# A change to a kernel

A Trainium2 kernel in raw Bass. Each change is traced through the code before it is run; then its result is given, and at the end why.

## The inputs

From the reference program:

~~~python
kernel_name = 'mk_prb_d1_jaxref_r8_69f707'
~~~

The reference program's inputs, by name, type and shape:

~~~text
L0_attn_x: float32 [16, 256, 128]
L0_attn_W: float32 [128, 128]
L0_attn_b: float32 [128]
L0_ffn_gate_w: float32 [8, 128]
L0_ffn_expert_bias: float32 [8]
L0_ffn_w_up: float32 [8, 176, 128]
L0_ffn_w_down: float32 [8, 128, 176]
L0_ffn_shared_w_up: float32 [176, 128]
L0_ffn_shared_w_down: float32 [128, 176]
~~~

## The kernel

This version passes the check below.

~~~python
from contextlib import ExitStack
import concourse.bass as bass
from concourse import mybir
ALU = mybir.AluOpType
ACT = mybir.ActivationFunctionType
F32 = mybir.dt.float32
BF16 = mybir.dt.bfloat16
I32 = mybir.dt.int32
U32 = mybir.dt.uint32
P = 128
D = 128
S = 256
E = 8
HID = 176
TAIL = HID - P
NH = E * HID
KT = NH // P
Q = 2
TILES = 4
CH = TILES * P
LN_EPS = 1e-5
ATT_EPS = 1e-7
W_AT, GATE_AT, B_AT, EB_AT, EARLY = 0, D, D + 32, D + 33, D + 33 + E
SUP_AT, SDOWN_AT, STAIL_AT, LATE = 0, 192, 192 + D, 192 + D + 2 * D
def moe_attention_kernel(nc, x, early, late, up, down, out):
    NCH = x.shape[0]
    with ExitStack() as ctx:
        def sb(name, shape, dt=F32):
            return ctx.enter_context(nc.sbuf_tensor(name, shape, dt))
        def ps(name, shape, dt=F32):
            return ctx.enter_context(nc.psum_tensor(name, shape, dt))
        def sem(name):
            return ctx.enter_context(nc.semaphore(name))
        early_sb = sb("early_sb", [P, EARLY])
        late_sb = sb("late_sb", [P, LATE])
        up_raw = sb("up_raw", [P, NH])
        down_raw = sb("down_raw", [P, KT, D])
        upT = sb("upT", [P, NH], BF16)
        downT = sb("downT", [P, KT, D], BF16)
        W_sb = early_sb[:, W_AT:W_AT + D]
        gateT = early_sb[:, GATE_AT:GATE_AT + 32]
        b_sb = early_sb[:, B_AT:B_AT + 1]
        ebias = early_sb[:, EB_AT:EB_AT + E]
        supT = late_sb[:, SUP_AT:SUP_AT + 192]
        sdown_main = late_sb[:, SDOWN_AT:SDOWN_AT + D]
        sdown_tail = late_sb[:, STAIL_AT:STAIL_AT + 2 * D]
        ident = sb("ident", [P, P])
        dist_i = sb("dist_i", [P, 3 * P], I32)
        dist = sb("dist", [P, 3 * P])
        inv_dist = sb("inv_dist", [P, 3 * P])
        decay = sb("decay", [P, 4 * P])
        iota_i = sb("iota_i", [P, E], I32)
        iota_e = sb("iota_e", [P, E])
        minus_half = sb("minus_half", [P, TILES])
        x_sb = sb("x_sb", [P, NCH, TILES, D])
        stats = sb("stats", [P, TILES, 6])
        meanvar = sb("meanvar", [P, 2, TILES, 2])
        var_eps = sb("var_eps", [P, TILES])
        rstd = sb("rstd", [P, 2, TILES])
        xn = sb("xn", [P, NCH, TILES, D + 2])
        xnT = sb("xnT", [P, 4, CH])
        xnTb = sb("xnTb", [P, 4, CH], BF16)
        projT = sb("projT", [P, 2, CH])
        weighted = sb("weighted", [P, 2, Q, 2 * S])
        probs = sb("probs", [P, 2, Q, 2 * S])
        rowsum = sb("rowsum", [P, Q, 2])
        rownorm = sb("rownorm", [P, Q, 2])
        resid = sb("resid", [P, 2, TILES, D])
        final = sb("final", [P, NCH, TILES, D])
        expneg = sb("expneg", [P, P])
        onep = sb("onep", [P, TILES, E])
        scores = sb("scores", [P, TILES, E])
        biased = sb("biased", [P, TILES, E])
        top8 = sb("top8", [P, TILES, E])
        top8_at = sb("top8_at", [P, TILES, E], U32)
        match = sb("match", [P, 2, TILES, E])
        chosen = sb("chosen", [P, TILES, E])
        gates = sb("gates", [P, 2, TILES, E])
        gated = sb("gated", [P, TILES, NH], BF16)
        hidden = sb("hidden", [P, TILES, NH], BF16)
        hiddenT = sb("hiddenT", [P, 2, TILES, KT, P], BF16)
        srelu = sb("srelu", [P, 2, CH + S])
        shidden = sb("shidden", [P, 2, CH + S])
        h_ps = ps("h_ps", [P, 3 * CH])
        dots_ps = [ps(f"dots{q}", [P, CH]) for q in range(Q)]
        small = ps("small", [P, CH])
        side = ps("side", [P, CH])
        out_ps = ps("out_ps", [P, CH])
        x_loaded = [sem(f"x_loaded{c}") for c in range(NCH)]
        early_loaded, late_loaded = sem("early_loaded"), sem("late_loaded")
        up_loaded, down_loaded = sem("up_loaded"), sem("down_loaded")
        up_cast, down_cast = sem("up_cast"), sem("down_cast")
        ident_step, ident_made = sem("ident_step"), sem("ident_made")
        iotas_made, ones_set, halves_set = sem("iotas_made"), sem("ones_set"), sem("halves_set")
        iota_e_made, decay_step, inverse_made, decay_made = (
            sem("iota_e_made"), sem("decay_step"), sem("inverse_made"), sem("decay_made"))
        stats_step, stats_ready, rstd_step, rstd_ready, xn_ready = (
            sem("stats_step"), sem("stats_ready"), sem("rstd_step"), sem("rstd_ready"), sem("xn_ready"))
        xT_made, xT_taken, xTb_ready = sem("xT_made"), sem("xT_taken"), sem("xTb_ready")
        logits_made, logits_taken = sem("logits_made"), sem("logits_taken")
        expT_made, expT_taken = sem("expT_made"), sem("expT_taken")
        proj_made, proj_taken = sem("proj_made"), sem("proj_taken")
        dots_made, dots_taken = sem("dots_made"), sem("dots_taken")
        tanh_done, exp_done, masked = sem("tanh_done"), sem("exp_done"), sem("masked")
        attn_made, attn_step, attn_taken = sem("attn_made"), sem("attn_step"), sem("attn_taken")
        topk_step, gates_ready = sem("topk_step"), sem("gates_ready")
        h_made, h_taken, squared = sem("h_made"), sem("h_taken"), sem("squared")
        hT_loaded = [[sem(f"hT_loaded{par}{t}") for t in range(TILES)] for par in range(2)]
        sup_made, sup_taken, sup_squared = sem("sup_made"), sem("sup_taken"), sem("sup_squared")
        out_made, final_ready, stored = sem("out_made"), sem("final_ready"), sem("stored")
        def wait(engine, s, value):
            if value > 0:
                engine.wait_ge(s, value)
        def hT_count(c):
            return 16 * (c // 2 + 1)
        block = ctx.enter_context(nc.Block())
        @block.sync
        def _(sp):
            def load_x(c):
                sp.dma_start(x_sb[:, c, :, :].rearrange("p t d -> p (t d)"), x[c, :, :]).then_inc(x_loaded[c], 16)
            def turn(c, t):
                sp.wait_ge(squared, TILES * c + t + 1)
                wait(sp, out_made, TILES * (c - 2) + t + 1)
                sp.dma_start_transpose(hiddenT[:, c % 2, t, :, :], hidden[:, t, :]).then_inc(hT_loaded[c % 2][t], 16)
            def store(c):
                sp.wait_ge(final_ready, c + 1)
                sp.dma_start(out[c, :, :], final[:, c, :, :].rearrange("p t d -> p (t d)")).then_inc(stored, 16)
            load_x(0)
            load_x(1)
            sp.dma_start(late_sb[:, :], late).then_inc(late_loaded, 16)
            for c in range(2, NCH):
                load_x(c)
            for k in range(1, NCH + 2):
                if k - 1 < NCH:
                    turn(k - 1, 0)
                    turn(k - 1, 1)
                    turn(k - 1, 2)
                if k >= 2:
                    store(k - 2)
                if k - 1 < NCH:
                    turn(k - 1, 3)
            sp.wait_ge(stored, 16 * NCH)
        @block.gpsimd
        def _(pool):
            g = nc.gpsimd
            g.memset(minus_half[:, :], -0.5).then_inc(halves_set, 1)
            g.memset(ident[:, :], 0.0).then_inc(ident_step, 1)
            pool.wait_ge(ident_step, 1)
            g.affine_select(out=ident[:, :], in_=ident[:, :], compare_op=ALU.not_equal, fill=1.0, base=0,
                            pattern=[[-1, P]], channel_multiplier=1).then_inc(ident_made, 1)
            g.iota(dist_i[:, 0:2 * P], pattern=[[1, 2 * P]], base=0, channel_multiplier=-1).then_inc(iotas_made, 1)
            g.iota(dist_i[:, 2 * P:3 * P], pattern=[[1, P]], base=-P, channel_multiplier=-1).then_inc(iotas_made, 1)
            g.iota(iota_i[:, :], pattern=[[1, E]], base=0, channel_multiplier=0).then_inc(iotas_made, 1)
            def rsqrt(c):
                wait(pool, rstd_ready, c)
                pool.wait_ge(stats_ready, c + 1)
                g.tensor_scalar(var_eps[:, :], meanvar[:, c % 2, :, 1], LN_EPS, None, ALU.add).then_inc(rstd_step, 1)
                pool.wait_ge(rstd_step, c + 1)
                if c == 0:
                    pool.wait_ge(halves_set, 1)
                wait(pool, xn_ready, TILES * (c - 1))
                g.tensor_tensor(rstd[:, c % 2, :], var_eps[:, :], minus_half[:, :], ALU.pow).then_inc(rstd_ready, 1)
            def finish_decay():
                pool.wait_ge(inverse_made, 1)
                for at in (3, 0):
                    g.affine_select(out=decay[:, at * P:(at + 1) * P], in_=decay[:, 0:P],
                                    compare_op=ALU.not_equal, fill=0.0, base=0, pattern=[[-1, P]],
                                    channel_multiplier=1).then_inc(decay_made, 1)
            def narrow(c):
                pool.wait_ge(xT_taken, c + 1)
                wait(pool, h_made, TILES * (c - 3))
                g.tensor_copy(xnTb[:, c % 4, :], xnT[:, c % 4, :]).then_inc(xTb_ready, 1)
            def mask(c, q):
                pool.wait_ge(exp_done, Q * c + q + 1)
                own = probs[:, c % 2, q, :].rearrange("p (n s) -> p n s", s=P)[:, 0:4:3, :]
                g.affine_select(out=own, in_=own, compare_op=ALU.not_equal, fill=0.0, base=0,
                                pattern=[[0, 2], [-1, P]], channel_multiplier=1).then_inc(masked, 1)
            def square_shared(c, part):
                pool.wait_ge(sup_taken, 2 * c + part + 1)
                wait(pool, out_made, TILES * (c - 1))
                cols = slice(0, CH) if part == 0 else slice(CH, CH + S)
                g.tensor_tensor(shidden[:, c % 2, cols], srelu[:, c % 2, cols], srelu[:, c % 2, cols], ALU.mult
                                ).then_inc(sup_squared, 1)
            def cast_down():
                pool.wait_ge(down_loaded, 16)
                g.tensor_copy(downT[:, :, :], down_raw[:, :, :]).then_inc(down_cast, 1)
            rsqrt(0)
            g.memset(xn[:, :, :, D:D + 2], 1.0).then_inc(ones_set, 1)
            for k in range(0, NCH + 1):
                if k + 1 < NCH:
                    rsqrt(k + 1)
                if k == 0:
                    finish_decay()
                if k < NCH:
                    narrow(k)
                if k >= 1:
                    square_shared(k - 1, 0)
                    square_shared(k - 1, 1)
                if k < NCH:
                    mask(k, 0)
                    mask(k, 1)
                if k == 0:
                    cast_down()
        @block.scalar
        def _(act):
            a = nc.scalar
            act.dma_start(early_sb[:, :], early).then_inc(early_loaded, 16)
            act.dma_start(up_raw[:, :], up).then_inc(up_loaded, 16)
            act.dma_start(down_raw[:, :, :].rearrange("p k d -> p (k d)"), down).then_inc(down_loaded, 16)
            def cast_up():
                act.wait_ge(up_loaded, 16)
                a.activation(upT[:, :], up_raw[:, :], ACT.Copy).then_inc(up_cast, 1)
            def take_xT(c):
                act.wait_ge(xT_made, c + 1)
                wait(act, sup_made, 2 * (c - 3))
                wait(act, dots_made, Q * (c - 3))
                wait(act, xTb_ready, c - 3)
                a.activation(xnT[:, c % 4, :], small[:, :], ACT.Copy).then_inc(xT_taken, 1)
            def exp_logits(c):
                act.wait_ge(logits_made, c + 1)
                wait(act, expT_made, c)
                a.activation(expneg[:, :], small[:, 0:P], ACT.Exp, scale=-1.0).then_inc(logits_taken, 1)
            def take_proj(c):
                act.wait_ge(proj_made, c + 1)
                wait(act, dots_made, Q * (c - 1))
                a.activation(projT[:, c % 2, :], small[:, :], ACT.Identity, bias=b_sb).then_inc(proj_taken, 1)
            def take_tanh(c, q):
                act.wait_ge(dots_taken, Q * c + q + 1)
                a.activation(weighted[:, c % 2, q, :], weighted[:, c % 2, q, :], ACT.Tanh).then_inc(tanh_done, 1)
            def take_exp(c, q):
                act.wait_ge(tanh_done, Q * c + q + 1)
                wait(act, attn_made, Q * (c - 2) + q + 1)
                a.activation(probs[:, c % 2, q, :], weighted[:, c % 2, q, :], ACT.Exp).then_inc(exp_done, 1)
            def relu_shared(c, part):
                act.wait_ge(sup_made, 2 * c + part + 1)
                wait(act, sup_squared, 2 * (c - 1))
                n = CH if part == 0 else S
                a.activation(srelu[:, c % 2, part * CH:part * CH + n], side[:, 0:n], ACT.Relu).then_inc(sup_taken, 1)
            def square(c, t):
                act.wait_ge(h_taken, TILES * c + t + 1)
                if c >= 1:
                    act.wait_ge(hT_loaded[(c - 1) % 2][t], hT_count(c - 1))
                a.activation(hidden[:, t, :], gated[:, t, :], ACT.Square).then_inc(squared, 1)
            for k in range(0, NCH + 1):
                f, c = k, k - 1
                if c >= 0:
                    square(c, 0)
                if f < NCH:
                    take_xT(f)
                    exp_logits(f)
                if k == 0:
                    cast_up()
                if c >= 0:
                    square(c, 1)
                if f < NCH:
                    if f == 0:
                        act.wait_ge(early_loaded, 16)
                    take_proj(f)
                if c >= 0:
                    relu_shared(c, 0)
                    square(c, 2)
                    relu_shared(c, 1)
                if f < NCH:
                    take_tanh(f, 0)
                    take_exp(f, 0)
                if c >= 0:
                    square(c, 3)
                if f < NCH:
                    take_tanh(f, 1)
                    take_exp(f, 1)
        @block.vector
        def _(dve):
            v = nc.vector
            def decay_distance():
                dve.wait_ge(iotas_made, 2)
                v.scalar_tensor_tensor(out=dist[:, :], in0=dist_i[:, :], scalar=-1.0, in1=dist_i[:, :],
                                       op0=ALU.mult, op1=ALU.max).then_inc(decay_step, 1)
                dve.wait_ge(iotas_made, 3)
                v.tensor_copy(iota_e[:, :], iota_i[:, :]).then_inc(iota_e_made, 1)
                dve.wait_ge(decay_step, 1)
                v.tensor_scalar(inv_dist[:, :], dist[:, :], ATT_EPS, None, ALU.add).then_inc(decay_step, 1)
            def decay_inverse():
                dve.wait_ge(decay_step, 2)
                v.reciprocal(decay[:, 0:3 * P], inv_dist[:, :]).then_inc(inverse_made, 1)
            def norm_stats(c):
                dve.wait_ge(x_loaded[c], 16)
                for t in range(TILES):
                    v.bn_stats(stats[:, t, :], x_sb[:, c, t, :]).then_inc(stats_step, 1)
                dve.wait_ge(stats_step, TILES * (c + 1))
                for t in range(TILES):
                    last = v.bn_aggr(meanvar[:, c % 2, t, :], stats[:, t, :])
                last.then_inc(stats_ready, 1)
            def normalize(c):
                dve.wait_ge(rstd_ready, c + 1)
                dve.wait_ge(stats_ready, c + 1)
                for t in range(TILES):
                    v.tensor_scalar(xn[:, c, t, 0:D], x_sb[:, c, t, :], meanvar[:, c % 2, t, 0:1],
                                    rstd[:, c % 2, t:t + 1], ALU.subtract, ALU.mult).then_inc(xn_ready, 1)
            K = 13
            def then(c, k):
                dve.wait_ge(topk_step, K * c + k)
            def route_scores(c):
                dve.wait_ge(expT_made, c + 1)
                v.tensor_scalar(onep[:, :, :], small[:, 0:P].rearrange("p (t e) -> p t e", t=TILES)[:, :, 0:E],
                                1.0, None, ALU.add).then_inc(expT_taken, 1)
                dve.wait_ge(expT_taken, c + 1)
                v.reciprocal(scores[:, :, :], onep[:, :, :]).then_inc(topk_step, 1)
                if c == 0:
                    dve.wait_ge(early_loaded, 16)
                then(c, 1)
                bias = ebias.rearrange("p (a e) -> p a e", a=1).to_broadcast([P, TILES, E])
                v.tensor_tensor(biased[:, :, :], scores[:, :, :], bias, ALU.add).then_inc(topk_step, 1)
            def route_top(c):
                then(c, 2)
                for t in range(TILES):
                    v.max(top8[:, t, :], biased[:, t, :]).then_inc(topk_step, 1)
                then(c, 6)
                for t in range(TILES):
                    v.max_index(top8_at[:, t, :], top8[:, t, :], biased[:, t, :]).then_inc(topk_step, 1)
            def route_match(c):
                if c == 0:
                    dve.wait_ge(iota_e_made, 1)
                then(c, 10)
                for j in range(2):
                    experts = iota_e[:, :].rearrange("p (a e) -> p a e", a=1).to_broadcast([P, TILES, E])
                    v.tensor_tensor(match[:, j, :, :], experts,
                                    top8_at[:, :, j:j + 1].to_broadcast([P, TILES, E]),
                                    ALU.is_equal).then_inc(topk_step, 1)
            def route_gates(c):
                then(c, 12)
                v.tensor_tensor(chosen[:, :, :], match[:, 0, :, :], match[:, 1, :, :], ALU.add).then_inc(topk_step, 1)
                then(c, 13)
                wait(dve, h_taken, TILES * (c - 1))
                v.tensor_tensor(gates[:, c % 2, :, :], chosen[:, :, :], scores[:, :, :], ALU.mult
                                ).then_inc(gates_ready, 1)
            def weigh(c, q):
                if c == 0 and q == 0:
                    dve.wait_ge(decay_made, 2)
                dve.wait_ge(dots_made, Q * c + q + 1)
                wait(dve, exp_done, Q * (c - 2) + q + 1)
                v.tensor_tensor(weighted[:, c % 2, q, :], dots_ps[q][:, :], decay[:, :], ALU.mult
                                ).then_inc(dots_taken, 1)
            def gate(c, t):
                dve.wait_ge(h_made, TILES * c + t + 1)
                if t == 0:
                    dve.wait_ge(gates_ready, c + 1)
                wait(dve, squared, TILES * (c - 1) + t + 1)
                share = gates[:, c % 2, t, :].rearrange("p (e a) -> p e a", a=1).to_broadcast([P, E, HID])
                v.scalar_tensor_tensor(out=gated[:, t, :].rearrange("p (e h) -> p e h", e=E),
                                       in0=h_ps[:, 0:NH].rearrange("p (e h) -> p e h", e=E), scalar=0.0, in1=share,
                                       op0=ALU.max, op1=ALU.mult).then_inc(h_taken, 1)
            def attend(c, q):
                dve.wait_ge(attn_made, Q * c + q + 1)
                sums = side[:, 0:2 * (D + 1)].rearrange("p (t n) -> p t n", t=2)[:, :, D]
                v.tensor_scalar(rowsum[:, q, :], sums, ATT_EPS, None, ALU.add).then_inc(attn_step, 1)
                dve.wait_ge(attn_step, 2 * (Q * c + q) + 1)
                v.reciprocal(rownorm[:, q, :], rowsum[:, q, :]).then_inc(attn_step, 1)
                dve.wait_ge(attn_step, 2 * (Q * c + q) + 2)
                for t in range(2):
                    last = v.scalar_tensor_tensor(
                        out=resid[:, c % 2, 2 * q + t, :], in0=side[:, t * (D + 1):t * (D + 1) + D],
                        scalar=rownorm[:, q, t:t + 1], in1=x_sb[:, c, 2 * q + t, :],
                        op0=ALU.mult, op1=ALU.add)
                last.then_inc(attn_taken, 1)
            def finish(c):
                dve.wait_ge(out_made, TILES * (c + 1))
                dve.wait_ge(attn_taken, Q * (c + 1))
                v.tensor_tensor(final[:, c, :, :].rearrange("p t d -> p (t d)"), out_ps[:, :],
                                resid[:, c % 2, :, :].rearrange("p t d -> p (t d)"), ALU.add
                                ).then_inc(final_ready, 1)
            norm_stats(0)
            normalize(0)
            decay_distance()
            decay_inverse()
            for k in range(0, NCH + 2):
                g, f, c, o = k + 1, k, k - 1, k - 2
                mid = 0 <= c < NCH
                if g < NCH:
                    norm_stats(g)
                if mid:
                    gate(c, 0)
                    attend(c, 0)
                if g < NCH:
                    normalize(g)
                if mid:
                    gate(c, 1)
                    attend(c, 1)
                if f < NCH:
                    route_scores(f)
                    route_top(f)
                if mid:
                    gate(c, 2)
                if f < NCH:
                    route_match(f)
                    weigh(f, 0)
                    route_gates(f)
                if mid:
                    gate(c, 3)
                if f < NCH:
                    weigh(f, 1)
                if o >= 0:
                    finish(o)
        @block.tensor
        def _(pe):
            t_ = nc.tensor
            def transpose_x(c):
                if c == 0:
                    pe.wait_ge(ident_made, 1)
                wait(pe, proj_taken, c)
                for t in range(TILES):
                    pe.wait_ge(xn_ready, TILES * c + t + 1)
                    last = t_.transpose(small[:, t * P:(t + 1) * P], xn[:, c, t, 0:D], ident[:, :])
                last.then_inc(xT_made, 1)
            def logits(c):
                if c == 0:
                    pe.wait_ge(early_loaded, 16)
                pe.wait_ge(xT_taken, c + 1)
                for t in range(TILES):
                    last = t_.matmul(small[32 * t:32 * t + 32, 0:P], gateT, xnT[:, c % 4, t * P:(t + 1) * P],
                                     start=True, stop=True)
                last.then_inc(logits_made, 1)
            def transpose_exp(c):
                pe.wait_ge(logits_taken, c + 1)
                t_.transpose(small[:, 0:P], expneg[:, :], ident[:, :]).then_inc(expT_made, 1)
            def project(c):
                pe.wait_ge(expT_taken, c + 1)
                t_.matmul(small[:, :], W_sb, xnT[:, c % 4, :], start=True, stop=True).then_inc(proj_made, 1)
            def dots(c, q):
                pe.wait_ge(proj_taken, c + 1)
                wait(pe, dots_taken, Q * (c - 1) + q + 1)
                for k in range(2):
                    at = q * S + k * P
                    last = t_.matmul(dots_ps[q][:, k * S:(k + 1) * S], xnT[:, c % 4, at:at + P],
                                     projT[:, c % 2, q * S:(q + 1) * S], start=True, stop=True)
                last.then_inc(dots_made, 1)
            def attend(c, q):
                pe.wait_ge(masked, Q * c + q + 1)
                if c == 0 and q == 0:
                    pe.wait_ge(ones_set, 1)
                if q == 0:
                    wait(pe, sup_taken, 2 * c)
                else:
                    pe.wait_ge(attn_taken, Q * c + 1)
                for t in range(2):
                    for k in range(2):
                        last = t_.matmul(side[:, t * (D + 1):(t + 1) * (D + 1)],
                                         probs[:, c % 2, q, k * S + t * P:k * S + (t + 1) * P],
                                         xn[:, c, 2 * q + k, 0:D + 1], start=(k == 0), stop=(k == 1))
                last.then_inc(attn_made, 1)
            def shared_main(c):
                if c == 0:
                    pe.wait_ge(late_loaded, 16)
                pe.wait_ge(attn_taken, Q * (c + 1))
                t_.matmul(side[:, :], supT[:, 0:P], xnT[:, c % 4, :], start=True, stop=True).then_inc(sup_made, 1)
            def shared_tail(c):
                pe.wait_ge(sup_taken, 2 * c + 1)
                for h in range(2):
                    last = t_.matmul(side[64 * h:64 * h + 64, 0:S], supT[:, P:P + 64],
                                     xnT[:, c % 4, h * S:(h + 1) * S], start=True, stop=True)
                last.then_inc(sup_made, 1)
            def up_tile(c, t):
                if c == 0 and t == 0:
                    pe.wait_ge(up_cast, 1)
                if t == 0:
                    pe.wait_ge(xTb_ready, c + 1)
                wait(pe, h_taken, TILES * c + t)
                for at in range(0, NH, CH):
                    to = min(at + CH, NH)
                    last = t_.matmul(h_ps[:, at:to], xnTb[:, c % 4, t * P:(t + 1) * P], upT[:, at:to],
                                     start=True, stop=True)
                last.then_inc(h_made, 1)
            def shared_down(c):
                pe.wait_ge(sup_squared, 2 * (c + 1))
                wait(pe, final_ready, c)
                pairs = out_ps[:, :].rearrange("p (h t d) -> p h t d", h=2, t=2)
                for i in range(2):
                    at = CH + i * P
                    t_.matmul(pairs[:, :, i, :], shidden[:, c % 2, at:at + P], sdown_tail, start=(i == 0), stop=False,
                              skip_group_check=True)
                for t in range(TILES):
                    t_.matmul(out_ps[:, t * P:(t + 1) * P], shidden[:, c % 2, t * P:(t + 1) * P], sdown_main,
                              start=False, stop=False, skip_group_check=True)
            def down_tile(c, t):
                if c == 0 and t == 0:
                    pe.wait_ge(down_cast, 1)
                pe.wait_ge(hT_loaded[c % 2][t], hT_count(c))
                for j in range(KT):
                    last = t_.matmul(out_ps[:, t * P:(t + 1) * P], hiddenT[:, c % 2, t, j, :], downT[:, j, :],
                                     start=False, stop=(j == KT - 1), skip_group_check=True)
                last.then_inc(out_made, 1)
            for k in range(0, NCH + 2):
                f, c, o = k, k - 1, k - 2
                front, mid, back = f < NCH, 0 <= c < NCH, o >= 0
                if mid:
                    up_tile(c, 0)
                    attend(c, 0)
                if front:
                    transpose_x(f)
                if back:
                    shared_down(o)
                if mid:
                    up_tile(c, 1)
                if front:
                    logits(f)
                if mid:
                    attend(c, 1)
                if back:
                    down_tile(o, 0)
                if front:
                    transpose_exp(f)
                if mid:
                    up_tile(c, 2)
                if back:
                    down_tile(o, 1)
                if front:
                    project(f)
                if mid:
                    shared_main(c)
                if back:
                    down_tile(o, 2)
                if front:
                    dots(f, 0)
                if mid:
                    up_tile(c, 3)
                    shared_tail(c)
                if front:
                    dots(f, 1)
                if back:
                    down_tile(o, 3)
def kernel(**inputs):
    import numpy as _np
    import concourse.bacc as _bacc
    from concourse import mybir as _mybir
    from concourse.bass_utils import run_bass_kernel_spmd as _run
    get = {n: _np.asarray(a) for n, a in inputs.items()}
    f32 = _np.float32
    x = get["L0_attn_x"]
    NB = x.shape[0]
    NCH = NB // Q
    x_in = x.reshape(NCH, Q, 2, P, D).transpose(0, 3, 1, 2, 4).reshape(NCH, P, TILES * D)
    early = _np.zeros((P, EARLY), f32)
    early[:, W_AT:W_AT + D] = get["L0_attn_W"]
    early[:, GATE_AT:GATE_AT + E] = get["L0_ffn_gate_w"].T
    early[:, B_AT] = get["L0_attn_b"]
    early[:, EB_AT:EB_AT + E] = get["L0_ffn_expert_bias"][None, :]
    late = _np.zeros((P, LATE), f32)
    late[:, SUP_AT:SUP_AT + HID] = get["L0_ffn_shared_w_up"].T
    sdown = get["L0_ffn_shared_w_down"].T
    late[:, SDOWN_AT:SDOWN_AT + D] = sdown[0:P]
    late[0:TAIL, STAIL_AT:STAIL_AT + D] = sdown[P:HID]
    late[64:64 + TAIL, STAIL_AT + D:STAIL_AT + 2 * D] = sdown[P:HID]
    up = get["L0_ffn_w_up"].reshape(NH, D).T
    down = get["L0_ffn_w_down"].transpose(0, 2, 1).reshape(KT, P, D).transpose(1, 0, 2).reshape(P, KT * D)
    nc = _bacc.Bacc("TRN2", target_bir_lowering=False, num_devices=1)
    arrays, args = {}, []
    for name, a in (("x", x_in), ("early", early), ("late", late), ("up", up), ("down", down)):
        a = _np.ascontiguousarray(a)
        arrays[f"in_{name}"] = a
        args.append(nc.dram_tensor(f"in_{name}", a.shape, _mybir.dt.from_np(a.dtype), kind="ExternalInput").ap())
    args.append(nc.dram_tensor("out_y", (NCH, P, TILES * D), _mybir.dt.float32, kind="ExternalOutput").ap())
    moe_attention_kernel(nc, *args)
    r = _run(nc, [arrays], core_ids=[0])
    y = r.results[0]["out_y"].reshape(NCH, P, Q, 2, D).transpose(0, 2, 3, 1, 4)
    return _np.ascontiguousarray(y.reshape(NB, S, D))
~~~

## The check

Each version is built for the chip and then run in the instruction-level simulator with its race detector on. The run must end, and the outputs must be finite and agree with the reference within bounds. A version can fail by a data race, a semaphore race, a deadlock, NaN or inf, wrong values, a read of memory that it has not written, or a refusal by the build. The simulator fills memory that was never written with NaN and refuses most reads of bytes that still belong to an earlier tile. The race detector takes semaphore waits and drains, with what follows from them, as order. Queue order serves between TensorE's matmuls and transposes, except in the row-tile case below; on another engine it does not order a compute instruction's write after an earlier compute instruction's read, whatever the distance. It also counts as data races, when nothing orders them, two engines on one PSUM bank and 32-partition quadrant, reads included; two matmuls from different row tiles of one tiling mode into one bank and quadrant; and two Pool instructions in which different Q7 cores both read or both write the same 16 partitions, the cores being counted from each operand's start partition. A wait on an engine's compute instruction covers its earlier compute instructions. Most reads of SBUF or PSUM bytes last written under another tensor's name are refused, padding included.

## Change 1, to the kernel above

~~~diff
--- before.py
+++ after.py
@@ -45,6 +45,7 @@
         sdown_main = late_sb[:, SDOWN_AT:SDOWN_AT + D]
         sdown_tail = late_sb[:, STAIL_AT:STAIL_AT + 2 * D]
         ident = sb("ident", [P, P])
+        ident_b = sb("ident_b", [P, P], BF16)
         dist_i = sb("dist_i", [P, 3 * P], I32)
         dist = sb("dist", [P, 3 * P])
         inv_dist = sb("inv_dist", [P, 3 * P])
@@ -77,12 +78,12 @@
         chosen = sb("chosen", [P, TILES, E])
         gates = sb("gates", [P, 2, TILES, E])
         gated = sb("gated", [P, TILES, NH], BF16)
-        hidden = sb("hidden", [P, TILES, NH], BF16)
         hiddenT = sb("hiddenT", [P, 2, TILES, KT, P], BF16)
         srelu = sb("srelu", [P, 2, CH + S])
         shidden = sb("shidden", [P, 2, CH + S])
         h_ps = ps("h_ps", [P, 3 * CH])
-        dots_ps = [ps(f"dots{q}", [P, CH]) for q in range(Q)]
+        dots_ps = ps("dots", [P, CH])
+        turn_ps = ps("turn", [P, CH])
         small = ps("small", [P, CH])
         side = ps("side", [P, CH])
         out_ps = ps("out_ps", [P, CH])
@@ -90,7 +91,7 @@
         early_loaded, late_loaded = sem("early_loaded"), sem("late_loaded")
         up_loaded, down_loaded = sem("up_loaded"), sem("down_loaded")
         up_cast, down_cast = sem("up_cast"), sem("down_cast")
-        ident_step, ident_made = sem("ident_step"), sem("ident_made")
+        ident_step, ident_made, identb_made = sem("ident_step"), sem("ident_made"), sem("identb_made")
         iotas_made, ones_set, halves_set = sem("iotas_made"), sem("ones_set"), sem("halves_set")
         iota_e_made, decay_step, inverse_made, decay_made = (
             sem("iota_e_made"), sem("decay_step"), sem("inverse_made"), sem("decay_made"))
@@ -105,23 +106,18 @@
         attn_made, attn_step, attn_taken = sem("attn_made"), sem("attn_step"), sem("attn_taken")
         topk_step, gates_ready = sem("topk_step"), sem("gates_ready")
         h_made, h_taken, squared = sem("h_made"), sem("h_taken"), sem("squared")
-        hT_loaded = [[sem(f"hT_loaded{par}{t}") for t in range(TILES)] for par in range(2)]
+        turned = sem("turned")
         sup_made, sup_taken, sup_squared = sem("sup_made"), sem("sup_taken"), sem("sup_squared")
         out_made, final_ready, stored = sem("out_made"), sem("final_ready"), sem("stored")
         def wait(engine, s, value):
             if value > 0:
                 engine.wait_ge(s, value)
-        def hT_count(c):
-            return 16 * (c // 2 + 1)
+        HALVES = [(0, 8), (8, KT)]
         block = ctx.enter_context(nc.Block())
         @block.sync
         def _(sp):
             def load_x(c):
                 sp.dma_start(x_sb[:, c, :, :].rearrange("p t d -> p (t d)"), x[c, :, :]).then_inc(x_loaded[c], 16)
-            def turn(c, t):
-                sp.wait_ge(squared, TILES * c + t + 1)
-                wait(sp, out_made, TILES * (c - 2) + t + 1)
-                sp.dma_start_transpose(hiddenT[:, c % 2, t, :, :], hidden[:, t, :]).then_inc(hT_loaded[c % 2][t], 16)
             def store(c):
                 sp.wait_ge(final_ready, c + 1)
                 sp.dma_start(out[c, :, :], final[:, c, :, :].rearrange("p t d -> p (t d)")).then_inc(stored, 16)
@@ -131,14 +127,8 @@
             for c in range(2, NCH):
                 load_x(c)
             for k in range(1, NCH + 2):
-                if k - 1 < NCH:
-                    turn(k - 1, 0)
-                    turn(k - 1, 1)
-                    turn(k - 1, 2)
                 if k >= 2:
                     store(k - 2)
-                if k - 1 < NCH:
-                    turn(k - 1, 3)
             sp.wait_ge(stored, 16 * NCH)
         @block.gpsimd
         def _(pool):
@@ -236,36 +226,44 @@
                 wait(act, sup_squared, 2 * (c - 1))
                 n = CH if part == 0 else S
                 a.activation(srelu[:, c % 2, part * CH:part * CH + n], side[:, 0:n], ACT.Relu).then_inc(sup_taken, 1)
-            def square(c, t):
-                act.wait_ge(h_taken, TILES * c + t + 1)
-                if c >= 1:
-                    act.wait_ge(hT_loaded[(c - 1) % 2][t], hT_count(c - 1))
-                a.activation(hidden[:, t, :], gated[:, t, :], ACT.Square).then_inc(squared, 1)
+            def square(c, t, half):
+                act.wait_ge(turned, 2 * (TILES * c + t) + half + 1)
+                wait(act, out_made, TILES * (c - 2) + t + 1)
+                at, to = HALVES[half]
+                src = turn_ps[:, :].bitcast(BF16)[:, 0:(to - at) * P]
+                a.activation(hiddenT[:, c % 2, t, at:to, :].rearrange("p k n -> p (k n)"), src, ACT.Square
+                             ).then_inc(squared, 1)
             for k in range(0, NCH + 1):
                 f, c = k, k - 1
-                if c >= 0:
-                    square(c, 0)
-                if f < NCH:
+                front, mid = f < NCH, c >= 0
+                if front:
                     take_xT(f)
+                if mid:
+                    square(c, 0, 0)
+                if front:
                     exp_logits(f)
                 if k == 0:
                     cast_up()
-                if c >= 0:
-                    square(c, 1)
-                if f < NCH:
-                    if f == 0:
-                        act.wait_ge(early_loaded, 16)
+                if mid:
+                    square(c, 0, 1)
+                    square(c, 1, 0)
+                    square(c, 1, 1)
+                if f == 0:
+                    act.wait_ge(early_loaded, 16)
+                if front:
                     take_proj(f)
-                if c >= 0:
+                if mid:
                     relu_shared(c, 0)
-                    square(c, 2)
+                    square(c, 2, 0)
+                    square(c, 2, 1)
                     relu_shared(c, 1)
-                if f < NCH:
+                if front:
                     take_tanh(f, 0)
                     take_exp(f, 0)
-                if c >= 0:
-                    square(c, 3)
-                if f < NCH:
+                if mid:
+                    square(c, 3, 0)
+                    square(c, 3, 1)
+                if front:
                     take_tanh(f, 1)
                     take_exp(f, 1)
         @block.vector
@@ -338,13 +336,13 @@
                     dve.wait_ge(decay_made, 2)
                 dve.wait_ge(dots_made, Q * c + q + 1)
                 wait(dve, exp_done, Q * (c - 2) + q + 1)
-                v.tensor_tensor(weighted[:, c % 2, q, :], dots_ps[q][:, :], decay[:, :], ALU.mult
+                v.tensor_tensor(weighted[:, c % 2, q, :], dots_ps[:, :], decay[:, :], ALU.mult
                                 ).then_inc(dots_taken, 1)
             def gate(c, t):
                 dve.wait_ge(h_made, TILES * c + t + 1)
                 if t == 0:
                     dve.wait_ge(gates_ready, c + 1)
-                wait(dve, squared, TILES * (c - 1) + t + 1)
+                wait(dve, turned, 2 * (TILES * (c - 1) + t) + 2)
                 share = gates[:, c % 2, t, :].rearrange("p (e a) -> p e a", a=1).to_broadcast([P, E, HID])
                 v.scalar_tensor_tensor(out=gated[:, t, :].rearrange("p (e h) -> p e h", e=E),
                                        in0=h_ps[:, 0:NH].rearrange("p (e h) -> p e h", e=E), scalar=0.0, in1=share,
@@ -368,6 +366,8 @@
                 v.tensor_tensor(final[:, c, :, :].rearrange("p t d -> p (t d)"), out_ps[:, :],
                                 resid[:, c % 2, :, :].rearrange("p t d -> p (t d)"), ALU.add
                                 ).then_inc(final_ready, 1)
+            dve.wait_ge(ident_made, 1)
+            v.tensor_copy(ident_b[:, :], ident[:, :]).then_inc(identb_made, 1)
             norm_stats(0)
             normalize(0)
             decay_distance()
@@ -427,10 +427,10 @@
                 t_.matmul(small[:, :], W_sb, xnT[:, c % 4, :], start=True, stop=True).then_inc(proj_made, 1)
             def dots(c, q):
                 pe.wait_ge(proj_taken, c + 1)
-                wait(pe, dots_taken, Q * (c - 1) + q + 1)
+                wait(pe, dots_taken, Q * c + q)
                 for k in range(2):
                     at = q * S + k * P
-                    last = t_.matmul(dots_ps[q][:, k * S:(k + 1) * S], xnT[:, c % 4, at:at + P],
+                    last = t_.matmul(dots_ps[:, k * S:(k + 1) * S], xnT[:, c % 4, at:at + P],
                                      projT[:, c % 2, q * S:(q + 1) * S], start=True, stop=True)
                 last.then_inc(dots_made, 1)
             def attend(c, q):
@@ -480,10 +480,21 @@
                 for t in range(TILES):
                     t_.matmul(out_ps[:, t * P:(t + 1) * P], shidden[:, c % 2, t * P:(t + 1) * P], sdown_main,
                               start=False, stop=False, skip_group_check=True)
+            def turn(c, t, half):
+                if c == 0 and t == 0 and half == 0:
+                    pe.wait_ge(identb_made, 1)
+                pe.wait_ge(h_taken, TILES * c + t + 1)
+                wait(pe, squared, 2 * (TILES * c + t) + half)
+                at, to = HALVES[half]
+                dst = turn_ps[:, :].bitcast(BF16)
+                for j in range(at, to):
+                    last = t_.transpose(dst[:, (j - at) * P:(j - at + 1) * P], gated[:, t, j * P:(j + 1) * P],
+                                        ident_b[:, :])
+                last.then_inc(turned, 1)
             def down_tile(c, t):
                 if c == 0 and t == 0:
                     pe.wait_ge(down_cast, 1)
-                pe.wait_ge(hT_loaded[c % 2][t], hT_count(c))
+                pe.wait_ge(squared, 2 * (TILES * c + t + 1))
                 for j in range(KT):
                     last = t_.matmul(out_ps[:, t * P:(t + 1) * P], hiddenT[:, c % 2, t, j, :], downT[:, j, :],
                                      start=False, stop=(j == KT - 1), skip_group_check=True)
@@ -499,34 +510,45 @@
                 if back:
                     shared_down(o)
                 if mid:
+                    turn(c, 0, 0)
                     up_tile(c, 1)
                 if front:
                     logits(f)
                 if mid:
                     attend(c, 1)
+                    turn(c, 0, 1)
                 if back:
                     down_tile(o, 0)
                 if front:
                     transpose_exp(f)
                 if mid:
+                    turn(c, 1, 0)
                     up_tile(c, 2)
                 if back:
                     down_tile(o, 1)
+                if mid:
+                    turn(c, 1, 1)
                 if front:
                     project(f)
                 if mid:
                     shared_main(c)
+                    turn(c, 2, 0)
+                    up_tile(c, 3)
                 if back:
                     down_tile(o, 2)
                 if front:
                     dots(f, 0)
                 if mid:
-                    up_tile(c, 3)
+                    turn(c, 2, 1)
                     shared_tail(c)
-                if front:
-                    dots(f, 1)
                 if back:
                     down_tile(o, 3)
+                if mid:
+                    turn(c, 3, 0)
+                if front:
+                    dots(f, 1)
+                if mid:
+                    turn(c, 3, 1)
 def kernel(**inputs):
     import numpy as _np
     import concourse.bacc as _bacc
~~~

### Trace

1. The diff, in order.
- Adds SBUF `ident_b` [128,128] bf16 and drops `hidden` [128,4,1408] bf16.
- PSUM: two `dots{q}` tensors become one `dots`, plus new `turn`.
- Semaphores: adds `identb_made` and `turned`, removes `hT_loaded`; adds `HALVES = [(0, 8), (8, KT)]`.
- SP loses the DMA transposes and keeps loads and stores.
- ACT `square(c, t, half)` reads `turn_ps` as bf16 and writes `hiddenT`; its loop is reordered.
- DVE: `weigh` reads the single `dots_ps`, `gate` waits on `turned`, and `ident_b` is copied at the start.
- PE: `dots` waits `Q * c + q`, new `turn` transposes, `down_tile` waits on `squared`, and the order is new.

2. Space. PSUM is `h_ps` 3 banks, then dots, turn, small, side and out at 1 each: 8 banks, exactly 16 KiB. SBUF loses 4*1408*2 = 11264 B and gains 256 B per partition. Both fit.

3. Shapes of `turn`. KT = 1408/128 = 11. Half 0 has 8 blocks of 128 bf16 = 2048 B, one full bank; half 1 has 3 blocks, 768 B. The bf16 view of 512 fp32 is 1024 elements, so `0:(to - at) * P` stays inside. The transpose takes bf16 data, a bf16 identity and bf16 output. The Trainium skill's PSUM page says a transpose writes the input dtype uncast and that 2-byte elements go as word pairs; each run here is 128 elements, even, starting at a multiple of 256 B, so each element lands in place. It also clears the bank's bits, but nothing accumulates in `turn`.

4. Does ACT read PSUM legally as bf16? ScalarE may read any dtype at element alignment; its output is SBUF `hiddenT`, so the narrow-write rule for PSUM is not touched. The slice `at:to` of KT is contiguous, so "p k n -> p (k n)" merges.

5. Values. `hiddenT[p, c%2, t, j, n]` must be hidden unit j*128+p of token n. The transpose of `gated[:, t, j*P:(j+1)*P]` gives exactly that, and the square is elementwise, so squaring after turning equals turning after squaring with the same bf16 rounding. `downT[:, j, :]` keeps the matching rows.

6. The `turn` bank. Could PE overwrite while ACT reads? Turn number n = 2*(4c+t)+half waits `squared >= n`, which is all earlier squares; `square` n waits `turned >= n+1`. First trip: turn 0 needs 0, square 0 needs 1, turn 1 needs 1. For c=1,t=2,half=1: n=13, waits 13. Strict alternation leaves no bank conflict.

7. The `dots` bank. dots(c,q) waits `dots_taken >= 2c+q`: dots(0,1) waits 1, dots(1,0) waits 2, which is weigh(0,1). weigh(c,q) waits `dots_made >= 2c+q+1`. The single bank alternates as well.

8. `gated` reuse. gate(c,t) waits turned 2*(4(c-1)+t)+2, the second half of turn(c-1,t). For c=1,t=0 this is 2; for c=2,t=3 it is 16. PE was the only reader left. Turn reads after `h_taken >= 4c+t+1`. Closed both ways.

9. `hiddenT` reuse. square(c,t,half) waits `out_made >= 4(c-2)+t+1`, the down_tile of chunk c-2 on that tile. At c=2,t=0 it waits 1. down_tile(c,t) waits squared 2*(4c+t+1), both halves: c=0,t=0 waits 2; c=1,t=3 waits 16. Only ACT increments `squared` and only PE increments `turned`, so no other increment can meet these waits.

10. `ident_b`. DVE waits `ident_made`, copies, increments; PE waits `identb_made` at the first turn. Pool makes `ident` without any wait on DVE, so startup cannot cycle.

11. Does a removed wait leave a WAR open? `resid[c%2]` is written by DVE attend(c) after finish(c-2) read it on the same engine. The `attn_step` waits inside attend complete on instructions issued after that finish, so they cover it, even at c=NCH-1 with no norm_stats. `weighted` holds through `exp_done`, `projT` through `dots_made >= 2(c-1)`, `xnT` through waits at c-3, and `shidden` through `out_made >= 4(c-1)`. `expneg` waits `expT_made`. None used `hT_loaded`.

12. Deadlock, middle trip k with f=k, c=k-1, o=k-2, in PE order. turn(c,0,0) needs gate(c,0), whose h_made is given by up_tile(c,0), and squared 8c from the previous trip. logits needs take_xT, now first on ACT. turn(c,0,1) needs square(c,0,0), which follows take_xT and waits out_made of c-2, finished in trip k-1. transpose_exp needs exp_logits, after square(c,0,0). turn(c,1,0) needs gate(c,1), after DVE attend(c,0), and square(c,0,1). turn(c,1,1) needs square(c,1,0), before take_proj. So far no loop.

13. Continuing. take_proj follows square(c,1,1), which needs turn(c,1,1), issued before project. project needs route_scores, after attend(c,1), already issued on PE. turn(c,2,0) needs gate(c,2), fed by up_tile(c,2). dots(f,0) needs take_proj. turn(c,2,1) needs square(c,2,0), after relu_shared(c,0), whose shared_main is issued. turn(c,3,0) needs gate(c,3), behind weigh(f,0), fed by dots(f,0), with up_tile(c,3) earlier; it also needs square(c,2,1). ACT then passes relu_shared(c,1) from shared_tail, and tanh/exp(f,0).

14. The tail: dots(f,1) needs weigh(f,0), before gate(c,3) on DVE. turn(c,3,1) needs square(c,3,0), after exp(f,0). weigh(f,1) needs dots(f,1), issued. The first trip has only front parts; `if f == 0` waits the early load. At k=NCH only mid and back run; at NCH+1 only back, with squared reaching 8*NCH as down_tile asks. SP's stores follow `final_ready`. No cycle.

15. Weighing. The riskiest new access is the one-bank `turn_ps` shared by PE and ACT; `wait(pe, squared, 2 * (TILES * c + t) + half)` closes it. The remaining doubt is how the builder takes the bf16 bitcast of a PSUM view. The forecast is that the version passes.

Verdict before the run: it passes the check (chance of passing: 88 in 100).

### Result

The version passed the check. It also gave the right result on a Trainium2 chip.

## Why change 1 passed

A near version deadlocked:

~~~text
DeadlockException: Deadlock detected!
simulate(): machine quiescent with 40 timeline(s) still parked — deadlock:
  core 0 I-118: parked on SemWait { wait: SyncWait { sync_type: semaphore, id: 130, ant_name: Some("xT_taken"), wait_mode: sem_ge_imm, wait_value: Some(2), wait_reg: None }, receive_overhead_ns: 35 }
  core 0 I-1290: parked on SemWait { wait: SyncWait { sync_type: semaphore, id: 130, ant_name: Some("xT_taken"), wait_mode: sem_ge_imm, wait_value: Some(2), wait_reg: None }, receive_overhead_ns: 29 }
[cut]
~~~

From that version to this one:

~~~diff
--- before.py
+++ after.py
@@ -236,31 +236,33 @@
             for k in range(0, NCH + 1):
                 f, c = k, k - 1
-                if c >= 0:
+                front, mid = f < NCH, c >= 0
+                if front:
+                    take_xT(f)
+                if mid:
                     square(c, 0, 0)
-                    square(c, 0, 1)
-                if f < NCH:
-                    take_xT(f)
+                if front:
                     exp_logits(f)
                 if k == 0:
                     cast_up()
-                if c >= 0:
+                if mid:
+                    square(c, 0, 1)
                     square(c, 1, 0)
                     square(c, 1, 1)
-                if f < NCH:
-                    if f == 0:
-                        act.wait_ge(early_loaded, 16)
+                if f == 0:
+                    act.wait_ge(early_loaded, 16)
+                if front:
                     take_proj(f)
-                if c >= 0:
+                if mid:
                     relu_shared(c, 0)
                     square(c, 2, 0)
                     square(c, 2, 1)
                     relu_shared(c, 1)
-                if f < NCH:
+                if front:
                     take_tanh(f, 0)
                     take_exp(f, 0)
-                if c >= 0:
+                if mid:
                     square(c, 3, 0)
                     square(c, 3, 1)
-                if f < NCH:
+                if front:
                     take_tanh(f, 1)
                     take_exp(f, 1)
~~~

The easiest place to break is the order in which ACT and PE meet the single `turn` bank. In trip k=1 PE issues `turn(c, 0, 0)`, `up_tile(c, 1)`, `logits(f)`, `attend(c, 1)`, `turn(c, 0, 1)`. `logits(1)` waits for `xT_taken` 2, so `turn(0,0,1)` cannot be reached until ACT has run `take_xT(1)`.

The near version put `square(c, 0, 0)` and `square(c, 0, 1)` ahead of `take_xT(f)`. `square(0,0,1)` waits `turned` >= 2, which only `turn(0,0,1)` gives, while `take_xT(1)` sits behind it on ACT. That closes a cycle. The message shows waits on `xT_taken` with value 2; they are likely those of `logits(1)` on PE and `narrow(1)` on Pool, the latter a victim. The message does not name them so.

Here `take_xT(f)` comes first. Its inputs, `transpose_x(f)` and older counts, need no square of this trip. Of this trip's PE work `square(c, 0, 0)` needs only `turn(c, 0, 0)`, issued before `logits` (its `out_made` wait is for chunk c-2), and `square(c, 0, 1)` comes after. The rule comes from the code: each engine's stream stops at its wait, so a wait must not need an increment that stands behind it through another engine. The bank itself alternates through `wait(pe, squared, 2 * (TILES * c + t) + half)` and ACT's wait on `turned`.

The trace in hindsight. The forecast was right. Step 12 decided it: "logits needs take_xT, now first on ACT", followed by the finding that `turn(c,0,1)` needs `square(c,0,0)`, which follows `take_xT`. The near version had `take_xT` behind both halves of `square(c, 0, ...)` instead. Steps 13 and 14 carried the same walk through the rest of the trip, and step 6 closed the bank with waits of 0, 1 and 13, which recount correctly.

Step 15 ranked the shared bank above the queue order, although the near version fell on the order. It left open how the builder takes the bf16 bitcast of a PSUM view; the pass settles that the build accepts it, and the chip run gave the right result.

To carry over. When a DMA hand-off is replaced by a one-bank exchange between PE and ACT, merge the two issue orders for a middle trip and check that no ACT wait needs a PE instruction behind a PE wait whose increment comes later on ACT.
